# Removal of waits judged redundant from the TensorE job scheduler of the decoder layer's first part (PSUM bank ring and operand waits)

A Trainium2 kernel in raw Bass, reviewed for correctness before it was run.

## The reference

~~~python
import numpy as np
import jax
import jax.numpy as jnp
def _softmax(x, axis=-1):
    return jax.nn.softmax(x, axis=axis)
def _gelu(x):
    return jax.nn.gelu(x, approximate=True)
def _silu(x):
    return jax.nn.silu(x)
def _sigmoid(x):
    return jax.nn.sigmoid(x)
def _layernorm(x, axis=-1, eps=1e-05):
    m = jnp.mean(x, axis=axis, keepdims=True)
    v = jnp.var(x, axis=axis, keepdims=True)
    return (x - m) / jnp.sqrt(v + eps)
def _scatter_add(tgt, idx, src, axis=0):
    return tgt.at[idx].add(src)
def _segment_sum(src, seg, n):
    return jax.ops.segment_sum(src, seg, n)
kernel_name = 'mk_decoder_postln_d1_seqx_r4_5c9d6a'
def setup_inputs(seed: int=0):
    np.random.seed(seed)
    _w = jnp.asarray
    def _rec_inputs():
        import jax
        import jax.numpy as jnp
        _rk = jax.random.key(seed)
        x = -0.0002928 + 1 * jax.random.normal(jax.random.fold_in(_rk, 1), (16, 256, 256), jnp.float32)
        _lenS = 256 - jax.random.randint(jax.random.fold_in(_rk, 7), (16,), 0, max(1, 256 // 4) + 1, jnp.int32)
        _lenS2 = 77 - jax.random.randint(jax.random.fold_in(_rk, 8), (16,), 0, max(1, 77 // 4) + 1, jnp.int32)
        _ctx_1024P = jax.random.normal(jax.random.fold_in(_rk, 11), (16, 16, 256), jnp.float32)
        _ctx_1024c = jax.random.dirichlet(jax.random.fold_in(_rk, 511), 0.3 * jnp.ones((16,), jnp.float32), (16, 77))
        _ctx_1024t = jnp.einsum('bsk,bkd->bsd', _ctx_1024c, _ctx_1024P)
        _ctx_1024t = _ctx_1024t * jax.lax.rsqrt(jnp.mean(jnp.square(_ctx_1024t)) + 1e-12) * 0.953939
        ctx_1024 = -1.39393e-06 + 0.999914 * (_ctx_1024t + 0.3 * jax.random.normal(jax.random.fold_in(_rk, 611), (16, 77, 256), jnp.float32))
        return (x, ctx_1024)
    x, ctx_1024 = _rec_inputs()
    def _L0_attn_setup():
        import jax, jax.numpy as jnp
        import numpy as np
        import math
        NUM_HEADS = 16
        SEGMENT_SIZE = 128
        DILATION = 2
        def hilbert_map(seq_len: int) -> np.ndarray:
            if seq_len <= 64:
                return np.arange(seq_len, dtype=np.int64)
            g = int(math.ceil(math.sqrt(seq_len)))
            fm = np.zeros(seq_len, dtype=np.int64)
            idx = 0
            for row in range(g):
                cols = range(g) if row % 2 == 0 else range(g - 1, -1, -1)
                for col in cols:
                    lp = row * g + col
                    if lp < seq_len and idx < seq_len:
                        fm[lp] = idx
                        idx += 1
            return fm
        key = jax.random.key(seed)
        k1, k2, k3 = jax.random.split(key, 3)
        B, S, D = (2, 2048, 256)
        x = jax.random.normal(k1, (B, S, D), dtype=jnp.float32)
        W_qkv = jax.random.normal(k2, (D, 3 * D), dtype=jnp.float32) * 0.02
        W_out = jax.random.normal(k3, (D, D), dtype=jnp.float32) * 0.02
        return {'x': x, 'W_qkv': W_qkv, 'W_out': W_out}
    _L0_attn_all = _L0_attn_setup()
    _L0_attn_in = {k: v for k, v in _L0_attn_all.items() if k in ('W_qkv', 'W_out')}
    del _L0_attn_all
    def _L0_xattn_setup():
        import jax, jax.numpy as jnp
        import numpy as np
        H = 16
        D_MODEL = 256
        D_K = D_MODEL // H
        key = jax.random.key(seed)
        ks = jax.random.split(key, 11)
        B, S = (2, 512)
        scale = 1.0 / np.sqrt(D_MODEL)
        inp = {'query': jax.random.normal(ks[0], (B, S, D_MODEL), dtype=jnp.float32), 'key': jax.random.normal(ks[1], (B, S, D_MODEL), dtype=jnp.float32), 'value': jax.random.normal(ks[2], (B, S, D_MODEL), dtype=jnp.float32), 'Wq': jax.random.normal(ks[3], (D_MODEL, D_MODEL), dtype=jnp.float32) * scale, 'bq': jnp.zeros((D_MODEL,), dtype=jnp.float32), 'Wk': jax.random.normal(ks[4], (D_MODEL, D_MODEL), dtype=jnp.float32) * scale, 'bk': jnp.zeros((D_MODEL,), dtype=jnp.float32), 'Wv': jax.random.normal(ks[5], (D_MODEL, D_MODEL), dtype=jnp.float32) * scale, 'bv': jnp.zeros((D_MODEL,), dtype=jnp.float32), 'Wo': jax.random.normal(ks[6], (D_MODEL, D_MODEL), dtype=jnp.float32) * scale, 'bo': jnp.zeros((D_MODEL,), dtype=jnp.float32)}
        return inp
    _L0_xattn_all = _L0_xattn_setup()
    _L0_xattn_in = {k: v for k, v in _L0_xattn_all.items() if k in ('Wq', 'bq', 'Wk', 'bk', 'Wv', 'bv', 'Wo', 'bo')}
    del _L0_xattn_all
    def _L0_ffn_setup():
        import jax, jax.numpy as jnp
        import numpy as np
        B, S, D, E, F = (2, 512, 256, 14, 512)
        key = jax.random.key(seed)
        k = jax.random.split(key, 4)
        h = jax.random.normal(k[0], (B, S, D), dtype=jnp.float32)
        router_w = jax.random.normal(k[1], (D, E), dtype=jnp.float32) * 0.02
        w1 = jax.random.uniform(k[2], (E, D, F), dtype=jnp.float32, minval=-1.0, maxval=1.0) * float(np.sqrt(6.0 / D))
        w2 = jax.random.uniform(k[3], (E, F, D), dtype=jnp.float32, minval=-1.0, maxval=1.0) * float(np.sqrt(6.0 / F))
        b1 = jnp.zeros((E, F), dtype=jnp.float32)
        b2 = jnp.zeros((E, D), dtype=jnp.float32)
        return {'h': h, 'router_w': router_w, 'w1': w1, 'b1': b1, 'w2': w2, 'b2': b2}
    _L0_ffn_all = _L0_ffn_setup()
    _L0_ffn_in = {k: v for k, v in _L0_ffn_all.items() if k in ('router_w', 'w1', 'b1', 'w2', 'b2')}
    del _L0_ffn_all
    return {'x': x, 'ctx_1024': ctx_1024, 'L0_attn_W_qkv': _L0_attn_in['W_qkv'], 'L0_attn_W_out': _L0_attn_in['W_out'], 'L0_xattn_Wq': _L0_xattn_in['Wq'], 'L0_xattn_bq': _L0_xattn_in['bq'], 'L0_xattn_Wk': _L0_xattn_in['Wk'], 'L0_xattn_bk': _L0_xattn_in['bk'], 'L0_xattn_Wv': _L0_xattn_in['Wv'], 'L0_xattn_bv': _L0_xattn_in['bv'], 'L0_xattn_Wo': _L0_xattn_in['Wo'], 'L0_xattn_bo': _L0_xattn_in['bo'], 'L0_ffn_router_w': _L0_ffn_in['router_w'], 'L0_ffn_w1': _L0_ffn_in['w1'], 'L0_ffn_b1': _L0_ffn_in['b1'], 'L0_ffn_w2': _L0_ffn_in['w2'], 'L0_ffn_b2': _L0_ffn_in['b2']}
def reference(x, ctx_1024, L0_attn_W_qkv, L0_attn_W_out, L0_xattn_Wq, L0_xattn_bq, L0_xattn_Wk, L0_xattn_bk, L0_xattn_Wv, L0_xattn_bv, L0_xattn_Wo, L0_xattn_bo, L0_ffn_router_w, L0_ffn_w1, L0_ffn_b1, L0_ffn_w2, L0_ffn_b2):
    import jax
    import jax.numpy as jnp
    def _L0_attn_ref(x, W_qkv, W_out):
        import jax, jax.numpy as jnp
        import numpy as np
        import math
        NUM_HEADS = 16
        SEGMENT_SIZE = 128
        DILATION = 2
        def hilbert_map(seq_len: int) -> np.ndarray:
            if seq_len <= 64:
                return np.arange(seq_len, dtype=np.int64)
            g = int(math.ceil(math.sqrt(seq_len)))
            fm = np.zeros(seq_len, dtype=np.int64)
            idx = 0
            for row in range(g):
                cols = range(g) if row % 2 == 0 else range(g - 1, -1, -1)
                for col in cols:
                    lp = row * g + col
                    if lp < seq_len and idx < seq_len:
                        fm[lp] = idx
                        idx += 1
            return fm
        B, S, Dm = x.shape
        H, Dh = (NUM_HEADS, Dm // NUM_HEADS)
        seg, dil = (SEGMENT_SIZE, DILATION)
        scale = Dh ** (-0.5)
        qkv = (x @ W_qkv).reshape(B, S, 3, H, Dh)
        q = jnp.transpose(qkv[:, :, 0], (0, 2, 1, 3))
        k = jnp.transpose(qkv[:, :, 1], (0, 2, 1, 3))
        v = jnp.transpose(qkv[:, :, 2], (0, 2, 1, 3))
        m = jnp.asarray(hilbert_map(S))
        q, k, v = (q[:, :, m], k[:, :, m], v[:, :, m])
        nseg = S // seg
        qs = q.reshape(B, H, nseg, seg, Dh)
        ks = k.reshape(B, H, nseg, seg, Dh)[:, :, :, ::dil]
        vs = v.reshape(B, H, nseg, seg, Dh)[:, :, :, ::dil]
        scores = jnp.einsum('bhnqd,bhnkd->bhnqk', qs, ks) * scale
        attn = jax.nn.softmax(scores, axis=-1)
        out = jnp.einsum('bhnqk,bhnkd->bhnqd', attn, vs).reshape(B, H, S, Dh)
        inv = jnp.argsort(m)
        out = out[:, :, inv]
        out = jnp.transpose(out, (0, 2, 1, 3)).reshape(B, S, Dm)
        return out @ W_out
    def _L0_xattn_ref(query, key, value, Wq, bq, Wk, bk, Wv, bv, Wo, bo):
        import jax, jax.numpy as jnp
        import numpy as np
        H = 16
        D_MODEL = 256
        D_K = D_MODEL // H
        B, S, _ = query.shape
        def proj(x, W, b):
            y = jnp.einsum('bsd,ed->bse', x, W) + b
            return y.reshape(B, -1, H, D_K).transpose(0, 2, 1, 3)
        q = proj(query, Wq, bq)
        k = proj(key, Wk, bk)
        v = proj(value, Wv, bv)
        scores = jnp.einsum('bhqd,bhkd->bhqk', q, k) / jnp.sqrt(jnp.float32(D_K))
        p = jax.nn.softmax(scores, axis=-1)
        ctx = jnp.einsum('bhqk,bhkd->bhqd', p, v)
        ctx = ctx.transpose(0, 2, 1, 3).reshape(B, S, H * D_K)
        out = jnp.einsum('bsd,ed->bse', ctx, Wo) + bo
        return out
    def _L0_ffn_ref(h, router_w, w1, b1, w2, b2):
        import jax, jax.numpy as jnp
        import numpy as np
        B, S, D, E, F = (2, 512, 256, 14, 512)
        Bb, Ss, Dd = h.shape
        x = h.reshape(-1, Dd)
        logits = x @ router_w
        assignments = jnp.argmax(logits, axis=-1)
        probs = jax.nn.softmax(logits, axis=-1)
        weights = jnp.take_along_axis(probs, assignments[:, None], axis=1)[:, 0]
        hid = jnp.einsum('nd,edf->nef', x, w1) + b1
        hid = jax.nn.gelu(hid, approximate=False)
        all_out = jnp.einsum('nef,efd->ned', hid, w2) + b2
        sel = jnp.take_along_axis(all_out, assignments[:, None, None], axis=1)[:, 0, :]
        moe_out = (sel * weights[:, None]).reshape(Bb, Ss, Dd)
        return moe_out
    x = _layernorm(x + _L0_attn_ref(x, L0_attn_W_qkv, L0_attn_W_out), axis=-1)
    x = _layernorm(x + _L0_xattn_ref(x, ctx_1024, ctx_1024, L0_xattn_Wq, L0_xattn_bq, L0_xattn_Wk, L0_xattn_bk, L0_xattn_Wv, L0_xattn_bv, L0_xattn_Wo, L0_xattn_bo), axis=-1)
    x = _layernorm(x + _L0_ffn_ref(x, L0_ffn_router_w, L0_ffn_w1, L0_ffn_b1, L0_ffn_w2, L0_ffn_b2), axis=-1)
    return x
_drawn_inputs = setup_inputs
def setup_inputs(seed=0):
    import zlib
    import numpy as np
    out = dict(_drawn_inputs(seed))
    spreads = {'L0_xattn_bq': (0.0, 0.1),
     'L0_xattn_bk': (0.0, 0.8),
     'L0_xattn_bv': (0.0, 0.1),
     'L0_xattn_bo': (0.0, 0.1),
     'L0_ffn_b1': (0.0, 0.668),
     'L0_ffn_b2': (0.0, 0.665)}
    factors = {'L0_attn_W_qkv': 2.84, 'L0_attn_W_out': 2.678}
    for name, (base, spread) in spreads.items():
        noise = np.random.default_rng([zlib.crc32(name.encode()), seed]).standard_normal(out[name].shape)
        drawn = base * np.exp(spread * noise) if base else spread * noise
        out[name] = jnp.asarray(drawn.astype(out[name].dtype))
    for name, factor in factors.items():
        out[name] = (out[name] * factor).astype(out[name].dtype)
    return out
~~~

## The kernel before

This version passed the check below.

Parts that the change does not touch are left out, as marked.

~~~python
from contextlib import ExitStack
import concourse.bass as bass
import numpy as np
from concourse import mybir
P = 128
F32 = mybir.dt.float32
U32 = mybir.dt.uint32
I32 = mybir.dt.int32
ALU = mybir.AluOpType
ACT = mybir.ActivationFunctionType
AX = mybir.AxisListType.X
EPS = 1e-5
class Signal:
    def __init__(self, sem, per, unit=1):
        self.sem, self.per, self.unit = sem, per, unit
    def at(self, b, k=None):
        k = self.per - 1 if k is None else k
        return (b * self.per + (k + 1)) * self.unit
def wait(eng, sig, b, k=None):
    if isinstance(b, int) and b < 0:
        return
    eng.wait_ge(sig.sem, sig.at(b, k))
def decoder_layer(nc, x, ctx_in, w_qkv, w_out, wq, bq, wk, bk, wv, bv, wo, bo, router_w, w1, b1, w2, b2, out):
    B, S, D = x.shape
    K2 = ctx_in.shape[1]
    E, _, F = w1.shape
    H = 16
    DH = D // H
    SEG = 128
    NSEG = S // SEG
    KEYS = SEG // 2
    KC = D // P
    FC = F // P
    HH = H // KC
    RT = 2
    RROWS, RH = P // RT, HH // RT
    NT = B * S // P
    TPB = S // P
    NTILE = NT + E - 1
    LIST = B * S
    LIST_ROWS = E * LIST + (E - 1) * P
    RW = 64
    SCALE = float(DH) ** -0.5
    CH = -(-HH * K2 // P)
    LASTROWS = HH * K2 - (CH - 1) * P
# ... lines 46 to 50 left out
    with ExitStack() as top:
        def alloc(stack, name, shape, dt=F32):
            return stack.enter_context(nc.sbuf_tensor(name, shape, dt))
        def psum(name, shape):
            return top.enter_context(nc.psum_tensor(name, shape, F32))
        def signal(name, per, unit=1):
            return Signal(top.enter_context(nc.semaphore(name)), per, unit)
# ... lines 58 to 100 left out
        with ExitStack() as part1:
# ... lines 102 to 114 left out
            xres = sb1("xres", [P, TPB, D])
            xT = sb1("xT", [P, KC, S])
            xkT = sb1("xkT", [P, KC, NSEG, KEYS])
            qT = sb1("qT", [P, KC, S])
# ... lines 119 to 137 left out
            x1r = sb1("x1r", [P, TPB, D])
            x1T = sb1("x1T", [P, KC, S])
            qxT = sb1("qxT", [P, KC, S])
            ctx_s = sb1("ctx_s", [P, D])
            ctxT = sb1("ctxT", [P, KC, K2])
            vT3 = sb1("vT3", [P, KC, 3, K2])
            kxT = sb1("kxT", [P, KC, K2])
            kxblk = sb1("kxblk", [P, KC, RH, K2])
            vX = sb1("vX", [P, CH, KC, 64])
            x2s = sb1("x2s", [P, TPB, D])
            x2T = sb1("x2T", [P, KC, S])
        fill = x2T[:].rearrange("p c s -> p (c s)")
        assert LIST_ROWS % P == 0
        w_raw = [qxT, oTx, x1r, x2s]
        XR = 6
        SLOTS_AHEAD, ROWS_AHEAD = 4, 3
# ... lines 154 to 170 left out
        lists = nc.dram_tensor("token_lists", (LIST_ROWS, 2), F32, kind="Internal").ap()
        x2_dram = nc.dram_tensor("x2_rows", (B * S, D), F32, kind="Internal").ap()
# ... lines 173 to 182 left out
        carried = signal("carried", 1)
        x_loaded = signal("x_loaded", 1, 16)
        xres_loaded = signal("xres_loaded", 1, 16)
        ctx_loaded = signal("ctx_loaded", 1, 16)
        experts_loaded = signal("experts_loaded", 2, 16)
        x2_stored = [signal(f"x2_stored{t}", 1, 16) for t in range(TPB)]
        UN = {"a": 2, "x": 4}
# ... lines 190 to 200 left out
        JN = {"xT": 2, "q": 2, "k": 1, "v": 2, "oa": 2, "x1T": 2, "ctxT": 1, "kx": 1, "qx": 2, "vT": 1, "vx": 2, "ox": 2,
              "x2T": 2, "rt": 1, "rk": 1}
        computed = {j: signal(f"computed_{j}", n) for j, n in JN.items()}
        taken = {j: signal(f"taken_{j}", n) for j, n in JN.items()}
        kblk_made = signal("kblk_made", 1)
        kxblk_made = signal("kxblk_made", 1)
# ... lines 207 to 212 left out
        STAGES = ("max", "less_max", "is_max", "weigh", "first", "count", "onehot", "count_tile", "gate_sum", "gate",
# ... lines 214 to 217 left out
        entered = [signal(f"entered{t}", 1, 16) for t in range(TPB)]
        part1_signals = [routed, gate_exp_done, token_stepped, x_loaded, xres_loaded,
                         ctx_loaded, *x2_stored, kblk_made, kxblk_made, x1r_made]
        for group in (sc_done, pT_done, pv_done, max_done, sub_done, exp_done, sum_done, rec_done, pT_copied,
                      scaled, o_taken, computed, taken, stats_done, mean_done, eps_added, rstd_done, ln_done):
            part1_signals += group.values()
        dve2 = signal("dve2", 1)
# ... lines 225 to 229 left out
        plan_spread = signal("plan_spread", 1)
        plan_ready = signal("plan_ready", 1)
        f_names = ("xgT_done", "xgT_copied", "h_done", "w1_copied_act", "w1_copied_dve",
                   "gelu_done", "y_done",
                   "bias_added", "res_done", "st3_done", "mv3_done", "ve3_done", "rs3_done", "ln3_done")
        f = {n: signal(n, 1) for n in f_names}
        gathered = [signal(f"gathered{m}", 1, 16) for m in range(XR)]
        b2_loaded = [signal(f"b2_loaded{m}", 1, 16) for m in range(XR)]
        slots_loaded = [signal(f"slots_loaded{m}", 1, 16) for m in range(XR)]
        stored = [signal(f"stored{m}", 1, 16) for m in range(XR)]
        def wait_ring(eng, ring, g, m, behind=0):
            wait(eng, ring[(m - behind) % XR], g + (m - behind) // XR)
        def exists(b):
            return not isinstance(b, int) or 0 <= b < B
        MB = 3
        JOBS = [
            [("ctxT", 0, 2), ("kx", 0, 2), ("ox", 0, 3), ("vT", 0, 2), ("x1T", 1, 2)],
            [("qx", 0, 2), ("qx", 1, 2), ("vx", 0, 2)],
            [("x2T", 0, 3), ("vx", 1, 2), ("ox", 1, 3)],
            [("oa", 0, 1), ("xT", 0, 0), ("xT", 1, 0)],
            [("k", 0, 0), ("rk", 0, 4), ("oa", 1, 1), ("v", 0, 0), ("q", 0, 0), ("q", 1, 0)],
            [("x2T", 1, 3), ("v", 1, 0), ("x1T", 0, 1), ("rt", 0, 3)],
        ]
        PE_ORDER = [
            ("job", "scores", "attend", "probT", "job"),
            ("scores", "attend", "probT"),
            ("attend", "probT", "scores"),
            ("attend", "scores", "probT"),
            ("attend", "probT", "scores", "job"),
            ("attend", "probT", "scores", "job"),
        ]
        ACT_ORDER = [
            ("job", "take_o", "probT", "job", "exp", "job"),
            ("take_o", "gate_exp", "probT", "job", "job", "exp", "job", "job"),
            ("probT", "take_o", "exp", "job", "job", "job"),
            ("take_o", "probT", "job", "job", "job", "exp", "job"),
            ("take_o", "probT", "job", "job", "exp", "job", "job"),
            ("probT", "take_o", "job", "job", "exp", "job", "job"),
        ]
        DVE_ORDER = [
            ("sum", "route", "reciprocal", "max", "route", "route", "less_max", "layernorm11", "job", "stats20", "mean20"),
            ("sum", "route", "reciprocal", "max", "route", "less_max", "layernorm20", "job"),
            ("sum", "route", "reciprocal", "max", "route", "less_max", "job", "job", "stats21", "mean21"),
            ("sum", "route", "reciprocal", "max", "route", "less_max", "job", "job", "stats10", "mean10"),
            ("sum", "reciprocal", "layernorm10", "max", "route", "less_max", "job", "job", "job", "stats11", "mean11"),
            ("layernorm21", "sum", "route", "reciprocal", "max", "route", "less_max"),
        ]
        POOL_ORDER = [
            ("rstd11", "scale"),
            ("rstd20", "scale", "kxblk"),
            ("scale",),
            ("scale", "x1r"),
            ("rstd10", "rstd21", "scale"),
            ("kblk", "scale", "enter"),
        ]
        FLAT = [j for step in JOBS for j in step]
        assert len(FLAT) % MB == 0
        UNITS = [("a", 0), ("a", 1), ("x", 0), ("x", 1), ("x", 2), ("x", 3)]
        LAG = {"a": 1, "x": 2}
        LAST_LAG = 4
        def job_before(n, i):
            for back in range(MB, 4 * len(FLAT), MB):
                m, it = (n - back) % len(FLAT), i + (n - back) // len(FLAT)
                if exists(it - FLAT[m][2]):
                    return FLAT[m][0], FLAT[m][1], it - FLAT[m][2]
            return None
        def unit_at(n, i):
            it = i + n // 6
            kind, k = UNITS[n % 6]
            return kind, k, it - LAG[kind], (n % 6) % 2
        def unit_before(n, i, by):
            for back in range(by, 24, by):
                u = unit_at(n - back, i)
                if exists(u[2]):
                    return u[:3]
            return None
        def wait_for(eng, signals, event):
            if event is not None:
                wait(eng, signals[event[0]], event[2], event[1])
        V_CHUNKS = [range(0, 3), range(3, CH)]
        def v_dims(ch):
            lo = 32 * G0[ch] // 64 * 64
            return lo, 32 * G0[ch] + 64
        def v_column(n, ch, h):
            k = 0 if ch in V_CHUNKS[0] else 1
            width = lambda c: v_dims(c)[1] - v_dims(c)[0]
            return sum(KC * width(c) for c in V_CHUNKS[k] if c < ch) + h * width(ch)
        def bank_of(n):
            return ps_m[:, n % MB, 0:256]
        def norm_of(what):
            return int(what[-2]), int(what[-1])
        def norm_batch(which, s, i):
            return i - (3 if which == 2 else 1 if s >= 3 else 2)
        def step_of(order, step, i, mine=lambda job: True):
            start = sum(len(s) for s in JOBS[:step])
            jobs = [(n, job, k, lag) for n, (job, k, lag) in enumerate(JOBS[step], start) if mine(job)]
            places = list(order) + ["job"] * (len(jobs) - order.count("job"))
            for what in places:
                if what != "job":
                    yield what, None
                elif jobs:
                    n, job, k, lag = jobs.pop(0)
                    if exists(i - lag):
                        yield what, (n, job, k, i - lag)
        block = top.enter_context(nc.Block())
        out_rows = out.rearrange("b s d -> (b s) d")
        def tail_of_part1(eng):
            for sig in part1_signals:
                eng.wait_ge(sig.sem, sig.at(B - 1))
        N_LOADS = 7
        def for_tiles(eng, one, extra):
            for j in range(NTILE + extra):
                one(j, j // XR, j % XR)
        def w1_copy(eng, copy, c, name, j, m):
            e = eng.value_load(e_i[0:1, j:j + 1], min_val=0, max_val=E - 1)
            wait(eng, f["h_done"], j - 2)
            copy(w1b[:, m % 2, c, :], w1s[:, bass.ds(e, 1), c, :].rearrange("p a f -> p (a f)")).then_inc(
                f[name].sem, 1)
        def every_batch(eng, iteration):
            for i in range(B + LAST_LAG):
                iteration(eng, i)
        def settled(eng):
            eng.sem_inc(carried.sem, 1)
        def sp_iteration(sp, i):
            p, a, c, z = i, i - 1, i - 2, i - 3
            if exists(a):
                wait(sp, taken["oa"], a - 1, 1)
                sp.dma_start(xres[:], x_tiles(a)).then_inc(xres_loaded.sem, 16)
                wait(sp, computed["ctxT"], a - 1)
                sp.dma_start(ctx_s[0:K2, :], row_of(ctx_in, a)).then_inc(ctx_loaded.sem, 16)
            if exists(z):
# ... lines 361 to 363 left out
                sp.dma_start(x2_tile(z, 1), x2s[:, 1, :]).then_inc(x2_stored[1].sem, 16)
            if not isinstance(i, int) or i < B - 1:
                sp.wait_ge(computed["xT"].sem, computed["xT"].at(p))
                sp.dma_start(xs[:], x_tiles(p + 1)).then_inc(x_loaded.sem, 16)
        def row_of(t, b):
            if isinstance(b, int):
# ... lines 370 to 389 left out
        def _(sp):
            def load(dst, src):
                sp.dma_start(dst, src).then_inc(w_loaded.sem, 16)
            sp.dma_start(xs[:], x_tiles(0)).then_inc(x_loaded.sem, 16)
            sp.dma_start(wqkv_s[:], w_qkv.rearrange("(c p) n -> p c n", p=P)).then_inc(qkv_loaded.sem, 16)
            for n, w in enumerate((wq, wk, wv, wo)):
# ... lines 396 to 434 left out
        def pe_scores(pe, n, i):
            kind, k, b, par = unit_at(n, i)
            if not exists(b):
                return
            wait_for(pe, sub_done, unit_before(n, i, 1))
            if kind == "a":
                if b == 0:
                    pe.wait_ge(taken["q"].sem, taken["q"].at(b))
                if k == 0:
                    pe.wait_ge(kblk_made.sem, kblk_made.at(b))
                for h in range(KC):
                    for r in range(RT):
                        rows = slice(r * RROWS, (r + 1) * RROWS)
                        last = nc.tensor.matmul(ps_s[:, r, h * RH * KEYS:(h + 1) * RH * KEYS],
                                                qT[rows, h, k * SEG:(k + 1) * SEG],
                                                kblk[rows, h, k].rearrange("p h k -> p (h k)"), start=True, stop=True)
            else:
                if k == 0:
                    pe.wait_ge(taken["qx"].sem, taken["qx"].at(b))
                    pe.wait_ge(kxblk_made.sem, kxblk_made.at(b))
                t, h = k // 2, k % 2
                for r in range(RT):
                    rows = slice(r * RROWS, (r + 1) * RROWS)
                    last = nc.tensor.matmul(ps_s[:, r, 0:RH * K2], qxT[rows, h, t * P:(t + 1) * P],
                                            kxblk[rows, h].rearrange("p h k -> p (h k)"),
                                            start=True, stop=True)
            last.then_inc(sc_done[kind].sem, 1)
        def pe_probT(pe, n, i):
            kind, k, b, par = unit_at(n, i)
            if not exists(b):
                return
            pe.wait_ge(scaled[kind].sem, scaled[kind].at(b, k))
            width = H * KEYS if kind == "a" else HH * K2
            for c in range(-(-width // P)):
                cols = min(P, width - c * P)
                last = transpose(ps_t[0:cols, c // 4, (c % 4) * P:(c % 4) * P + P],
                                 prob[:, n % 3, c * P:c * P + cols])
            last.then_inc(pT_done[kind].sem, 1)
        def pe_attend(pe, n, i):
            kind, k, b, par = unit_at(n, i)
            if not exists(b):
                return
            pe.wait_ge(pT_copied[kind].sem, pT_copied[kind].at(b, k))
            if kind == "a":
                for h in range(KC):
                    for g in range(HH // 2):
                        r, of_row = divmod(g, RH // 2)
                        chunk = (r * KC + h) * (RH // 2) + of_row
                        pair = h * (HH // 2) + g
                        last = nc.tensor.matmul(ps_o[32 * g:32 * g + 32, h * P:(h + 1) * P],
                                                vA[:, k, 32 * pair:32 * pair + 32],
                                                probT[:, par, chunk * P:(chunk + 1) * P], start=True, stop=True)
            else:
                h = k % 2
                for part in range(2):
                    for g in range(HH // 2):
                        c = 2 * g * K2 // P + part
                        rows = LASTROWS if c == CH - 1 else P
                        off = 32 * (g - G0[c])
                        last = nc.tensor.matmul(ps_o[32 * g:32 * g + 32, 0:P], vX[0:rows, c, h, off:off + 32],
                                                probT[0:rows, par, c * P:(c + 1) * P],
                                                start=(part == 0), stop=(part == 1))
            last.then_inc(pv_done[kind].sem, 1)
        def pe_job(pe, n, job, k, b, i):
            dst = bank_of(n)
            wait_for(pe, taken, job_before(n, i))
            def project(lhs, rhs, dst=dst, width=D):
                for c in range(KC):
                    last = nc.tensor.matmul(dst[:, 0:width], lhs(c), rhs(c), start=(c == 0), stop=(c == KC - 1))
                return last
            cols = slice(k * P, (k + 1) * P)
            if job == "xT":
                pe.wait_ge(x_loaded.sem, x_loaded.at(b))
                for c in range(KC):
                    last = transpose(dst[:, c * P:(c + 1) * P], xs[:, k, c * P:(c + 1) * P])
            elif job == "x1T":
                pe.wait_ge(ln_done[1].sem, ln_done[1].at(b, k))
                for c in range(KC):
                    last = transpose(dst[:, c * P:(c + 1) * P], x1[:, k, c * P:(c + 1) * P])
            elif job == "x2T":
                pe.wait_ge(ln_done[2].sem, ln_done[2].at(b, k))
                for c in range(KC):
                    last = transpose(dst[:, c * P:(c + 1) * P], x2s[:, k, c * P:(c + 1) * P])
            elif job == "ctxT":
                pe.wait_ge(ctx_loaded.sem, ctx_loaded.at(b))
                for c in range(KC):
                    last = nc.tensor.transpose(dst[:, c * P:c * P + K2], ctx_s[0:K2, c * P:(c + 1) * P],
                                               ident[0:K2, 0:K2])
            elif job == "q":
                pe.wait_ge(taken["xT"].sem, taken["xT"].at(b))
                last = project(lambda c: wqkv_s[:, c, cols], lambda c: xT[:, c, :])
            elif job == "k":
                pe.wait_ge(taken["xT"].sem, taken["xT"].at(b))
                for h in range(KC):
                    last = project(lambda c: wqkv_s[:, c, D + h * P:D + (h + 1) * P],
                                   lambda c: xkT[:, c].rearrange("p s k -> p (s k)"), dst[:, h * P:], P)
            elif job == "v":
                pe.wait_ge(taken["xT"].sem, taken["xT"].at(b))
                for c in range(KC):
                    heads = wqkv_s[:, c, 2 * D:3 * D].rearrange("p (g o d) -> p g o d", o=2, d=DH)
                    for o in range(2):
                        last = nc.tensor.matmul(dst[o * KEYS:(o + 1) * KEYS, 0:P], xkT[:, c, k, :], heads[:, :, o, :],
                                                start=(c == 0), stop=(c == KC - 1))
            elif job == "oa":
                pe.wait_ge(o_taken["a"].sem, o_taken["a"].at(b, k))
                last = project(lambda c: oTa[:, c, cols], lambda c: wout_s[:, c, :])
            elif job == "qx":
                pe.wait_ge(taken["x1T"].sem, taken["x1T"].at(b))
                last = project(lambda c: wT[:, 0, c, cols], lambda c: x1T[:, c, :])
            elif job == "kx":
                pe.wait_ge(taken["ctxT"].sem, taken["ctxT"].at(b))
                for h in range(KC):
                    last = project(lambda c: wT[:, 1, c, h * P:(h + 1) * P],
                                   lambda c: ctxT[:, c, :], dst[:, h * P:], K2)
            elif job == "vT":
                pe.wait_ge(taken["ctxT"].sem, taken["ctxT"].at(b))
                for h in range(KC):
                    last = project(lambda c: wT[:, 2, c, h * P:(h + 1) * P], lambda c: ctxT[:, c, :], dst[:, h * P:], K2)
            elif job == "vx":
                pe.wait_ge(taken["vT"].sem, taken["vT"].at(b))
                settled(pe)
                for ch in V_CHUNKS[k]:
                    off = ch * P % K2
                    lo, hi = v_dims(ch)
                    for h in range(KC):
                        at = v_column(n, ch, h)
                        last = nc.tensor.transpose(ps_m[:, n % MB, at:at + hi - lo],
                                                   vT3[lo:hi, h].rearrange("p r k -> p (r k)")[:, off:off + P],
                                                   ident[lo:hi, lo:hi])
            elif job == "ox":
                pe.wait_ge(o_taken["x"].sem, o_taken["x"].at(b, 2 * k + 1))
                last = project(lambda c: oTx[:, c, cols], lambda c: wT[:, 3, c, :])
            elif job == "rt":
                pe.wait_ge(taken["x2T"].sem, taken["x2T"].at(b))
                for t in range(TPB):
                    last = project(lambda c: x2T[:, c, t * P:(t + 1) * P], lambda c: router_s[:, c, :],
                                   dst[:, t * RW:], RW)
            elif job == "rk":
                pe.wait_ge(routed.sem, routed.at(b, STAGES.index("count_tile")))
                nc.tensor.matmul(dst[:, 0:RW], tri[:], onehot[:], start=True, stop=False)
                last = nc.tensor.matmul(dst[:, 0:RW], ones[:], before[:], start=False, stop=True)
            last.then_inc(computed[job].sem, 1)
        def pe_weights(pe, s):
            if s == 0:
                pe.wait_ge(square_loaded.sem, square_loaded.at(0))
                pe.wait_ge(w_loaded.sem, 16 * N_LOADS)
                for job in ("xT", "q", "k", "v"):
                    pe.wait_ge(taken[job].sem, taken[job].at(0))
                for n in range(4):
                    for c in range(KC):
                        for r in range(KC):
                            last = transpose(w_banks[n][:, c * D + r * P:c * D + (r + 1) * P],
                                             w_raw[n][:, r, c * P:(c + 1) * P])
                last = nc.tensor.transpose(ps_m[:, 1, 0:E * FC], oTa[0:E * FC, 0, 0:P], ident[0:E * FC, 0:E * FC])
                last.then_inc(squares_done.sem, 1)
            elif s == 1:
                pe.wait_ge(wT_drained.sem, 1)
                for c in range(KC):
                    last = nc.tensor.matmul(ps_m[:, 2, 0:D], bv_s[:, c:c + 1].to_broadcast([P, P]), wT[:, 3, c, :],
                                            start=(c == 0), stop=(c == KC - 1))
                last.then_inc(wT_ready.sem, 1)
            elif s == 2:
                pe.wait_ge(consts_ready.sem, 1)
                pe.wait_ge(bo_ready.sem, 1)
        def pe_iteration(pe, i):
            for s in range(6):
                for what, job in step_of(PE_ORDER[s], s, i):
                    if what == "scores":
                        pe_scores(pe, s, i)
                    elif what == "probT":
                        pe_probT(pe, s - 2, i)
                    elif what == "attend":
                        pe_attend(pe, s - 3, i)
                    else:
                        pe_job(pe, *job, i)
                if isinstance(i, int) and i == 1:
                    pe_weights(pe, s)
        @block.tensor
        def _(pe):
            pe.wait_ge(ident_made.sem, 1)
            pe.wait_ge(qkv_loaded.sem, qkv_loaded.at(0))
# ... lines 616 to 661 left out
        def act_probT(act, n, i):
            kind, k, b, par = unit_at(n, i)
            if not exists(b):
                return
            act.wait_ge(pT_done[kind].sem, pT_done[kind].at(b, k))
# ... lines 667 to 672 left out
        def act_take_o(act, n, i):
            kind, k, b, par = unit_at(n, i)
            if not exists(b):
                return
            act.wait_ge(pv_done[kind].sem, pv_done[kind].at(b, k))
# ... lines 678 to 684 left out
        def act_exp(act, n, i):
            kind, k, b, par = unit_at(n, i)
            if not exists(b):
                return
            width = H * KEYS if kind == "a" else HH * K2
# ... lines 690 to 692 left out
        def act_take(act, n, job, k, b):
# ... lines 694 to 696 left out
            cols = slice(k * P, (k + 1) * P)
            if job == "xT":
                nc.scalar.copy(xT[:, :, cols], pair)
                grid = pair.rearrange("p c (r o k e) -> p c r o k e", o=2, k=8, e=2)
                dst = xkT[:, :, k].rearrange("p c (r o k) -> p c r o k", o=2, k=8)
# ... lines 702 to 707 left out
            elif job == "v":
# ... lines 709 to 711 left out
                for o in range(2):
                    rows = slice(o * KEYS, (o + 1) * KEYS)
                    last = nc.scalar.copy(dst[rows, :, o, :], src[rows, 0:P].rearrange("p (g d) -> p g d", d=DH))
            elif job == "x1T":
                last = nc.scalar.copy(x1T[:, :, cols], pair)
            elif job == "ctxT":
                last = nc.scalar.copy(ctxT[:], pair[:, :, 0:K2])
            elif job == "vT":
                for h in range(KC):
                    last = nc.scalar.copy(vT3[:, h], pair[:, h, None, 0:K2].to_broadcast([P, 3, K2]))
            elif job == "kx":
                for c in range(KC):
                    last = nc.scalar.activation(kxT[:, c, :], pair[:, c, 0:K2], ACT.Identity, bias=bk_s[:, c:c + 1])
            elif job == "qx":
                last = nc.scalar.activation(qxT[:, k, :], src, ACT.Identity, bias=bq_s[:, k:k + 1])
            elif job == "x2T":
                last = nc.scalar.copy(x2T[:, :, cols], pair)
            elif job == "rt":
                last = nc.scalar.copy(logits[:], src[:, 0:TPB * RW].rearrange("p (t e) -> p t e", t=TPB)[:, :, 0:E])
            last.then_inc(taken[job].sem, 1)
        BY_DVE = ("oa", "ox", "vx", "rk")
        def act_gate_exp(act, b):
            if not exists(b):
                return
            act.wait_ge(routed.sem, routed.at(b, STAGES.index("less_max")))
# ... lines 737 to 746 left out
        def act_iteration(act, i):
            for s in range(6):
                for what, job in step_of(ACT_ORDER[s], s, i, lambda j: j not in BY_DVE):
                    if what == "probT":
                        act_probT(act, s - 2, i)
# ... lines 752 to 794 left out
        def dve_max(dve, n, i):
            kind, k, b, par = unit_at(n, i)
            if not exists(b):
                return
            s, p, _, m, mb = unit_views(kind, par, n % 3)
            dve.wait_ge(sc_done[kind].sem, sc_done[kind].at(b, k))
            nc.vector.tensor_reduce(m, s, axis=AX, op=ALU.max).then_inc(max_done[kind].sem, 1)
        def dve_less_max(dve, n, i):
            kind, k, b, par = unit_at(n, i)
            if not exists(b):
                return
            s, p, _, m, mb = unit_views(kind, par, n % 3)
            dve.wait_ge(max_done[kind].sem, max_done[kind].at(b, k))
            nc.vector.tensor_tensor(p, s, mb, ALU.subtract).then_inc(sub_done[kind].sem, 1)
        def dve_sum(dve, n, i):
            kind, k, b, par = unit_at(n, i)
            if not exists(b):
                return
            heads, width = (H, KEYS) if kind == "a" else (HH, K2)
# ... lines 814 to 817 left out
        def dve_reciprocal(dve, n, i):
            kind, k, b, par = unit_at(n, i)
            if not exists(b):
                return
            heads = H if kind == "a" else HH
            dve.wait_ge(sum_done[kind].sem, sum_done[kind].at(b, k))
            nc.vector.reciprocal(rden[:, par, 0:heads], den[:, par, 0:heads]).then_inc(rec_done[kind].sem, 1)
        def dve_take(dve, n, job, k, b):
            src = bank_of(n)
            dve.wait_ge(computed[job].sem, computed[job].at(b, k))
            if job == "vx":
                wait(dve, pv_done["x"], b - 1)
                runs = [[0, 1], [2]] if k == 0 else [[3, 4]]
                for run in runs:
# ... lines 832 to 834 left out
                    last = nc.vector.tensor_tensor(vX[:, run[0]:run[0] + m], values[:, :, :, skip:skip + 64],
                                                   vmask[:, run[0]:run[0] + m, None, :].to_broadcast([P, m, KC, 64]),
                                                   ALU.mult)
                last.then_inc(taken[job].sem, 1)
                return
            if job == "rk":
                nc.vector.tensor_copy(rank[:], src[:, 0:TPB * E].rearrange("p (t e) -> p t e", t=TPB)).then_inc(
                    taken[job].sem, 1)
                return
            which = 1 if job == "oa" else 2
            s = sums(which, k)
            if job == "oa":
                if k == 0:
                    dve.wait_ge(xres_loaded.sem, xres_loaded.at(b))
                add = xres[:, k, :]
            else:
                add = x1r[:, k, :]
            nc.vector.tensor_tensor(s[:], src, add, ALU.add).then_inc(taken[job].sem, 1)
        def dve_stats(dve, which, k, b):
            if not exists(b):
                return
            wait(dve, taken["oa" if which == 1 else "ox"], b, k)
            nc.vector.bn_stats(st[:, 2 * (which - 1) + k, :], sums(which, k)[:]).then_inc(stats_done[which].sem, 1)
        def dve_mean(dve, which, k, b):
            if not exists(b):
                return
            q = 2 * (which - 1) + k
# ... lines 862 to 865 left out
        def dve_layernorm(dve, which, k, b):
            if not exists(b):
                return
            q = 2 * (which - 1) + k
# ... lines 870 to 877 left out
        def dve_route(dve, stage, b):
            if not exists(b):
                return
            n = STAGES.index(stage)
            if n == 0:
                dve.wait_ge(taken["rt"].sem, taken["rt"].at(b))
                wait(dve, routed, b - 1)
            else:
# ... lines 886 to 913 left out
            elif stage == "pick":
                dve.wait_ge(taken["rk"].sem, taken["rk"].at(b))
                last = nc.vector.tensor_tensor(rank[:], rank[:], hot, ALU.mult)
            elif stage == "place":
# ... lines 918 to 949 left out
        def _(dve):
# ... lines 951 to 983 left out
            def one(j, g, m):
# ... lines 985 to 1003 left out
                if two_back:
                    wait(dve, f["res_done"], j - 2)
                    nc.vector.bn_stats(st3[:, q, :], ys[:, q, :]).then_inc(f["st3_done"].sem, 1)
                    wait(dve, f["st3_done"], j - 2)
                    settled(dve)
                    nc.vector.bn_aggr(mv3[:, q, :], st3[:, q, :]).then_inc(f["mv3_done"].sem, 1)
                    wait(dve, f["mv3_done"], j - 2)
# ... lines 1011 to 1015 left out
        def pool_rstd(pool, which, k, b):
            if not exists(b):
                return
            q = 2 * (which - 1) + k
# ... lines 1020 to 1024 left out
        def pool_scale(pool, n, i):
            kind, k, b, par = unit_at(n, i)
            if not exists(b):
                return
            heads, width = (H, KEYS) if kind == "a" else (HH, K2)
# ... lines 1030 to 1033 left out
        def pool_kxblk(pool, b):
            if not exists(b):
                return
            pool.wait_ge(taken["kx"].sem, taken["kx"].at(b))
            for h in range(KC):
                last = nc.gpsimd.tensor_tensor(kxblk[:, h], kxT[:, h, None, :].to_broadcast([P, RH, K2]),
                                               kmask[:, :, None].to_broadcast([P, RH, K2]), ALU.mult)
            last.then_inc(kxblk_made.sem, 1)
        def pool_x1r(pool, b):
            if not exists(b):
                return
            pool.wait_ge(ln_done[1].sem, ln_done[1].at(b))
            nc.gpsimd.tensor_tensor(x1r[:], x1[:], bo_s[:, None, :].to_broadcast([P, TPB, D]),
                                    ALU.add).then_inc(x1r_made.sem, 1)
        def pool_kblk(pool, b):
            if not exists(b):
                return
            pool.wait_ge(taken["k"].sem, taken["k"].at(b))
            for h in range(KC):
                last = nc.gpsimd.tensor_tensor(
# ... lines 1054 to 1078 left out
        def pool_enter(pool, b):
            if not exists(b):
                return
            if isinstance(b, int) and b == 0:
                pool.sem_inc(token_stepped.sem, 1)
            else:
                for t in range(TPB):
                    wait(pool, entered[t], b - 1)
                settled(pool)
                nc.gpsimd.tensor_tensor(member_no, member_no, batch_step[:], ALU.add).then_inc(
                    token_stepped.sem, 1)
            for t in range(TPB):
                pool.wait_ge(routed.sem, routed.at(b))
                pool.wait_ge(token_stepped.sem, token_stepped.at(b))
                settled(pool)
                nc.gpsimd.indirect_dma_start(lists, bass.IndirectOffsetOnAxis(ap=place_i[:, t:t + 1], axis=0),
                                             member[:, t, :], None, bounds_check=LIST_ROWS - 1,
                                             oob_is_err=False).then_inc(entered[t].sem, 16)
        @block.gpsimd
        def _(pool):
# ... lines 1099 to 1148 left out
            def gather(j, g, m):
# ... lines 1150 to 1152 left out
                wait_ring(pool, slots_loaded, g, m)
                settled(pool)
                nc.gpsimd.indirect_dma_start(xg[:, m, :], None, x2_dram,
                                             bass.IndirectOffsetOnAxis(ap=slots_no[:, j, 0:1], axis=0),
                                             bounds_check=B * S - 1, oob_is_err=False).then_inc(gathered[m].sem, 16)
            def one(j, g, m):
                if j + ROWS_AHEAD < NTILE:
                    gather(j + ROWS_AHEAD, g + (m + ROWS_AHEAD) // XR, (m + ROWS_AHEAD) % XR)
                if j >= 4:
                    r = (m - 4) % XR
                    wait_ring(pool, stored, g, m, 4 + XR)
                    wait(pool, f["ln3_done"], j - 4)
                    settled(pool)
                    nc.gpsimd.indirect_dma_start(out_rows,
                                                 bass.IndirectOffsetOnAxis(ap=slots_no[:, j - 4, 0:1], axis=0),
                                                 yo[:, r, :], None, bounds_check=B * S - 1,
                                                 oob_is_err=False).then_inc(stored[r].sem, 16)
                if 2 <= j <= NTILE + 1:
                    q = (m - 2) % 2
                    wait(pool, f["ve3_done"], j - 2)
                    wait(pool, f["ln3_done"], j - 4)
                    settled(pool)
                    nc.gpsimd.tensor_tensor(rs3[:, q:q + 1], ve3[:, q:q + 1], neg_half[:], ALU.pow).then_inc(
                        f["rs3_done"].sem, 1)
# ... lines 1177 to 1181 left out
_INS = ["x", "ctx_1024", "L0_attn_W_qkv", "L0_attn_W_out", "L0_xattn_Wq", "L0_xattn_bq", "L0_xattn_Wk",
        "L0_xattn_bk", "L0_xattn_Wv", "L0_xattn_bv", "L0_xattn_Wo", "L0_xattn_bo", "L0_ffn_router_w", "L0_ffn_w1",
        "L0_ffn_b1", "L0_ffn_w2", "L0_ffn_b2"]
def kernel(**inputs):
# ... lines 1186 to 1189 left out
    for name in _INS:
        a = np.ascontiguousarray(inputs[name])
        arrays[f"in_{name}"] = a
        args.append(nc.dram_tensor(f"in_{name}", a.shape, mybir.dt.from_np(a.dtype), kind="ExternalInput").ap())
    shape = inputs["x"].shape
    args.append(nc.dram_tensor("out", shape, mybir.dt.float32, kind="ExternalOutput").ap())
# ... lines 1196 to 1199 left out
~~~

## The change

The change thins the semaphore waits that TensorE executes in `pe_job`. A new set `RING_HELD` names the jobs whose wait for the previous occupant of their `ps_m` bank is already implied by another wait TensorE has made, so the ring wait is skipped for them. Operand waits that repeat an earlier one of the same batch (`xT`, `q`, `v`, `vT`, second `qx`, `vx`) are dropped as well. The schedule, buffers and arithmetic stay as they were.

~~~diff
--- before.py
+++ after.py
@@ -286,8 +286,9 @@
         assert len(FLAT) % MB == 0
         UNITS = [("a", 0), ("a", 1), ("x", 0), ("x", 1), ("x", 2), ("x", 3)]
         LAG = {"a": 1, "x": 2}
         LAST_LAG = 4
+        RING_HELD = {("kx", 0), ("oa", 0), ("oa", 1), ("ox", 0), ("qx", 0), ("rk", 0), ("vx", 0), ("vx", 1), ("x2T", 0)}
         def job_before(n, i):
             for back in range(MB, 4 * len(FLAT), MB):
                 m, it = (n - back) % len(FLAT), i + (n - back) // len(FLAT)
                 if exists(it - FLAT[m][2]):
@@ -496,16 +497,18 @@
                                                 start=(part == 0), stop=(part == 1))
             last.then_inc(pv_done[kind].sem, 1)
         def pe_job(pe, n, job, k, b, i):
             dst = bank_of(n)
-            wait_for(pe, taken, job_before(n, i))
+            if (job, k) not in RING_HELD:
+                wait_for(pe, taken, job_before(n, i))
             def project(lhs, rhs, dst=dst, width=D):
                 for c in range(KC):
                     last = nc.tensor.matmul(dst[:, 0:width], lhs(c), rhs(c), start=(c == 0), stop=(c == KC - 1))
                 return last
             cols = slice(k * P, (k + 1) * P)
             if job == "xT":
-                pe.wait_ge(x_loaded.sem, x_loaded.at(b))
+                if k == 0:
+                    pe.wait_ge(x_loaded.sem, x_loaded.at(b))
                 for c in range(KC):
                     last = transpose(dst[:, c * P:(c + 1) * P], xs[:, k, c * P:(c + 1) * P])
             elif job == "x1T":
                 pe.wait_ge(ln_done[1].sem, ln_done[1].at(b, k))
@@ -520,17 +523,15 @@
                 for c in range(KC):
                     last = nc.tensor.transpose(dst[:, c * P:c * P + K2], ctx_s[0:K2, c * P:(c + 1) * P],
                                                ident[0:K2, 0:K2])
             elif job == "q":
-                pe.wait_ge(taken["xT"].sem, taken["xT"].at(b))
                 last = project(lambda c: wqkv_s[:, c, cols], lambda c: xT[:, c, :])
             elif job == "k":
                 pe.wait_ge(taken["xT"].sem, taken["xT"].at(b))
                 for h in range(KC):
                     last = project(lambda c: wqkv_s[:, c, D + h * P:D + (h + 1) * P],
                                    lambda c: xkT[:, c].rearrange("p s k -> p (s k)"), dst[:, h * P:], P)
             elif job == "v":
-                pe.wait_ge(taken["xT"].sem, taken["xT"].at(b))
                 for c in range(KC):
                     heads = wqkv_s[:, c, 2 * D:3 * D].rearrange("p (g o d) -> p g o d", o=2, d=DH)
                     for o in range(2):
                         last = nc.tensor.matmul(dst[o * KEYS:(o + 1) * KEYS, 0:P], xkT[:, c, k, :], heads[:, :, o, :],
@@ -538,22 +539,20 @@
             elif job == "oa":
                 pe.wait_ge(o_taken["a"].sem, o_taken["a"].at(b, k))
                 last = project(lambda c: oTa[:, c, cols], lambda c: wout_s[:, c, :])
             elif job == "qx":
-                pe.wait_ge(taken["x1T"].sem, taken["x1T"].at(b))
+                if k == 0:
+                    pe.wait_ge(taken["x1T"].sem, taken["x1T"].at(b))
                 last = project(lambda c: wT[:, 0, c, cols], lambda c: x1T[:, c, :])
             elif job == "kx":
                 pe.wait_ge(taken["ctxT"].sem, taken["ctxT"].at(b))
                 for h in range(KC):
                     last = project(lambda c: wT[:, 1, c, h * P:(h + 1) * P],
                                    lambda c: ctxT[:, c, :], dst[:, h * P:], K2)
             elif job == "vT":
-                pe.wait_ge(taken["ctxT"].sem, taken["ctxT"].at(b))
                 for h in range(KC):
                     last = project(lambda c: wT[:, 2, c, h * P:(h + 1) * P], lambda c: ctxT[:, c, :], dst[:, h * P:], K2)
             elif job == "vx":
-                pe.wait_ge(taken["vT"].sem, taken["vT"].at(b))
-                settled(pe)
                 for ch in V_CHUNKS[k]:
                     off = ch * P % K2
                     lo, hi = v_dims(ch)
                     for h in range(KC):
~~~

## The check

The check is the build for the chip, then a run in the instruction-level simulator with its race detector on. The run must end, and the outputs must be finite and agree with the reference within bounds. The ways it can end:

A. it passes
B. a data race: two accesses to the same memory (SBUF, PSUM or DRAM) that nothing orders, a PSUM bank conflict among them
C. a semaphore race: a wait that different increments can meet, or an increment or clear that is not ordered with a wait and can change what the wait sees
D. deadlock or hang: instructions wait on each other for ever, whether the build finds the cycle, the simulator stops, or the run times out
E. NaN or inf turns up in an output or on the way
F. wrong values: finite, but they differ from the reference by more than the check allows
G. a read of memory that was never written or still holds another tile's data, or an access out of bounds
H. the build refuses the kernel: no space, an operand or instruction that the hardware rules do not allow, or a check of the builder such as low-precision accumulation
I. the chip stops the program with an error

## The review, before the run

Only TensorE waits and its `settled(pe)` increment of `carried` change, so shapes, dtypes, numerics, the other increments and initialisation are as in the version that passed. Fewer waits with the other increments unchanged cannot deadlock. Nothing shown waits on `carried`, so dropping `settled(pe)` is harmless. What is left is ordering.

**Operand waits**
- `xT` 1 directly follows `xT` 0, which waits for `x_loaded`. Safe.
- `q` and `v` come after `k` of the same batch, which keeps `taken["xT"]`. Safe.
- `vT` comes after `kx`, which waits for `taken["ctxT"]`. Safe.
- `qx` 1 comes after `qx` 0. Safe.
- `vx` reads `vT3`. ScalarE takes step 0 in the order ctxT, kx, vT, x1T1. `qx` 0 waits for x1T1, so vT has been taken. Safe.

**Ring waits**

`FLAT` has 24 jobs and bank = n % 3. The predecessors are:
- `kx` (1) after x1T0 of the last trip: ScalarE took it before ctxT, which `kx` awaits. Safe.
- `ox` 0 (2) after rt, or v0 at i=3: ScalarE took either before the `take_o` that `o_taken["x"]` reports. Safe.
- `vx` 0 (7) after x1T1: covered by `qx` 0's wait. Safe.
- `vx` 1 (9) after qx1: scores of (x,0) in step 2 wait for `taken["qx"]`. Safe.
- `x2T` 0 (8) after qx0: same wait. At i=18 the predecessor is ox0, which VectorE takes before layernorm20. Safe.
- `oa` 0 (11) after x2T0, qx0 (i=2) or v0 (i=1): ScalarE takes each before step 3's `take_o`. The bias matmul in bank 2 at i=1 is closed by `bo_ready`. Safe.
- `rk` (15) after xT0: `k` waits for it. At i=16 and 17 the predecessor is vx1, taken in VectorE step 2, before `count_tile` in step 3. At i=18 and 19 it is the previous rk. Safe.
- `oa` 1 (16) after xT1: `k` again. At i=16 it is ox1 (VectorE step 2); step 4's scores wait for `sub_done` of unit 3, from VectorE step 3. Safe.

**`qx` 0 (n=5, bank 2): least trusted**

Its predecessor is ox0 (n=2), which is in `BY_DVE`. VectorE reads the bank in `nc.vector.tensor_tensor(s[:], src, add, ALU.add)`. VectorE step 0 ends `"less_max", "layernorm11", "job", "stats20", "mean20"`, so the ox0 read comes after both less_max and layernorm11.

TensorE waits before `qx` 0 in step 1:
- Scores of unit 1 wait for `sub_done` of unit 0. That less_max is two places before the ox0 read.
- Attend of unit -2 waits for `pT_copied`, from ScalarE step 0.
- ProbT of unit -1 waits for `scaled`. It rests on a reciprocal early in VectorE step 0. Pool's `rstd20`, which would prove ox0 taken, belongs to Pool step 1.
- `qx` 0 waits for `taken["x1T"]`, hence layernorm11 of the same step. That is one place before the ox0 read.

None of these reaches the ox0 read. The removed wait was `taken["ox"]` at 2(i-3)+1, for example 1 at i=3. It was the only edge from this read to the matmul that overwrites bank 2 with `start=True`. Both jobs exist for i=3 to 17, so the pair is unordered 15 times.

In time VectorE probably finishes first, because x1T1 still needs two transposes and a ScalarE copy. The values may therefore be right, but a detector that follows semaphore order should report a PSUM read against a PSUM write. The PSUM page of the Trainium skill also says that a TensorE write and a VectorE access to one bank and quadrant at once is an error.

The doubt is in the left-out dispatch. If VectorE's less_max in step s handled unit s-1, or Pool's scale in step s handled unit s-2, the edge would exist. The orders argue against both: `rstd20` and `rstd10` stand before `scale`, which suits scale of unit s-1. A less_max of unit s-1 would make VectorE stall on ox0.

Chances: A 0.19, B 0.75, C 0.01, D 0.01, E 0.005, F 0.02, G 0.005, H 0.005, I 0.005.
Forecast: B

## The result

The version failed with a data race.

~~~text
PsumBankConflict: PSUM bank conflict (core 0): PE WRITE(ps_m) and the earlier DVE READ(ps_m) both use PSUM bank 6, partitions 0-31, and nothing orders them: the earlier instruction is DVE instruction #62 and engine PE is only synchronized with DVE instructions through #61. Two engines may not access one 2048-byte PSUM bank within the same 32-partition quadrant at the same time, reads included and whether or not their bytes overlap (here partitions 0-127 on DVE and 0-127 on PE): the bank is one single-ported RAM per partition and the hardware does not arbitrate. On trn2 the NEFF runs to completion and NRT reports TRAINIUM_NC_ERROR_TYPE_PSUM_COLLISION (NRT_EXEC_COMPLETED_WITH_ERR, code 1004), a colliding read can return corrupted data and a colliding Activation or DVE write is mostly dropped; measured for every pairing of a PE write, an Activation read or write and a DVE read or write in one block, clean across quadrants and across banks. Order the two with a semaphore wait, or put them on different banks. (neuron-cc's scheduler fences such pairs, in a pass concourse does not run; Tile serializes the accesses to each PSUM bank.)
Prior Instruction I-11587 : DVE TensorTensor wait:S[computed_ox]>=1 out=[dt.float32@sum2_set:[[256, 128], [1, 256]]] in=[dt.float32@ps_m_set+1024:[[1536, 128], [1, 256]], dt.float32@x1r_set:[[512, 128], [1, 256]]] op=AluOpType.add  update:S[taken_ox]++1
Current Instruction I-2068 :  PE Matmult wait:S[taken_x1T]>=4 out=[dt.float32@ps_m_set+1024:[[1536, 128], [1, 256]]] in=[dt.float32@x1T_set:[[512, 128], [1, 256]], dt.float32@wT_set:[[2048, 128], [1, 128]]] start_tensor_calc=True stop_tensor_calc=False tile_size=(128, 128) tile_position=(0, 0) 
~~~

## The repair

A later version passed the same check. Against the failing version:

~~~diff
--- before.py
+++ after.py
@@ -281,19 +281,20 @@
             ("scale", "x1r"),
             ("rstd10", "rstd21", "scale"),
             ("kblk", "scale", "enter"),
         ]
         FLAT = [j for step in JOBS for j in step]
         assert len(FLAT) % MB == 0
         UNITS = [("a", 0), ("a", 1), ("x", 0), ("x", 1), ("x", 2), ("x", 3)]
         LAG = {"a": 1, "x": 2}
         LAST_LAG = 4
-        RING_HELD = {("kx", 0), ("oa", 0), ("oa", 1), ("ox", 0), ("qx", 0), ("rk", 0), ("vx", 0), ("vx", 1), ("x2T", 0)}
+        RING_HELD = {("kx", 0), ("oa", 0), ("oa", 1), ("ox", 0), ("qx", 1), ("rk", 0), ("rt", 0), ("vT", 0), ("vx", 0), ("vx", 1),
+                     ("x2T", 0)}
         def job_before(n, i):
             for back in range(MB, 4 * len(FLAT), MB):
                 m, it = (n - back) % len(FLAT), i + (n - back) // len(FLAT)
                 if exists(it - FLAT[m][2]):
                     return FLAT[m][0], FLAT[m][1], it - FLAT[m][2]
             return None
         def unit_at(n, i):
             it = i + n // 6
             kind, k = UNITS[n % 6]
~~~

## Why

**The fault.** The set `RING_HELD` contains `("qx", 0)`. For that job, `if (job, k) not in RING_HELD:` skips `wait_for(pe, taken, job_before(n, i))`. In `FLAT`, `qx` 0 is job 5 and `ox` 0 is job 2. With `MB = 3`, both use `ps_m[:, 2]`. The skipped wait was on `taken["ox"]`, which the VectorE read of the bank increments itself: `nc.vector.tensor_tensor(s[:], src, add, ALU.add).then_inc(taken[job].sem, 1)`.

**The trip.** The prior instruction waits for `computed_ox` at 1. That is `at(0, 0)`, so batch 0, k 0, and with lag 3 it belongs to i = 3. The current instruction waits for `taken_x1T` at 4. That is `at(1)` with two increments per batch, so batch 1, and with lag 2 it is also i = 3. Both operands lie at `ps_m_set+1024` in rows of 1536 floats, which is the third 512-float bank. The tool calls it PSUM bank 6. The matmul has `start_tensor_calc=True` and unoffset `x1T_set` and `wT_set` operands, so it is the first matmul of `qx` 0.

**Why no other wait covers it.** VectorE's order in step 0 ends `"less_max", "layernorm11", "job", "stats20", "mean20"`, and the job at i = 3 is `ox` 0. The strongest remaining chain runs backwards from the matmul:
- `qx` 0 waits for `taken["x1T"]`;
- ScalarE's copy of `x1T` 1 waits for TensorE's transposes;
- those wait for `ln_done[1].at(b, k)`, which is layernorm11 of batch 1.

That instruction comes just before the `ox` add. The tool's numbers fit this, though it does not name #61: the read is DVE instruction #62, and TensorE is synchronized only through #61. The chain ends one instruction short.

The two jobs coexist for i = 3 to 17. The report shows the first conflict only; that the other trips conflict too follows from the unchanged order and is not run.

**The repair.** Taking `("qx", 0)` out of `RING_HELD` restores the wait. `job_before(5, 3)` gives `("ox", 0, 0)`, so TensorE waits for `taken_ox` at 1, which only the add can supply. This is a real edge from the read to the overwrite, so it cures the race and does not merely hide it.

The added entries have nothing to do with the fault. They skip further ring waits whose cover can be read from the code:
- `qx` 1 (job 6) follows `vT` (job 3) in its bank. ScalarE takes `vT` before `x1T` 1, whose take `qx` 0 awaits.
- `vT` (job 3) follows `ctxT` (job 0), whose take `kx` awaits.
- `rt` (job 23) follows `x2T` 1 (job 20), and `rt` awaits `taken["x2T"]`.

The operand waits dropped by the change (`xT` 1, `q`, `v`, `qx` 1, `vT`, `vx`) stay dropped in the passing version, so none of them caused the failure.

**Not settled.** Restoring only the `qx` 0 wait, without the added entries, is not run. Whether the two accesses would overlap in time is not shown, nor whether the failing version's values would have matched.

## On a chip

It could do harm: the PSUM page of the Trainium skill says a TensorE write meeting a VectorE read in one bank and quadrant raises a collision error and that colliding reads mostly return wrong data; the tool message likewise names the collision error and says that a colliding read can return corrupted data. Harm needs the `ox` add to be still pending or running when the matmul writes. By the code the add directly follows layernorm11, while two transposes and a ScalarE copy lie between layernorm11 and `qx` 0, so overlap looks unlikely, but no run on a chip is shown.

## The review in hindsight

The review was right and named the pair, the bank and the trip before the run. The deciding step was to leave ScalarE's order and look at who empties the bank: "Its predecessor is ox0 (n=2), which is in `BY_DVE`". It then placed the strongest remaining wait against that read: layernorm11 is "one place before the ox0 read". The tool's "#62" against "through #61" is that same gap, and the waits at 1 and 4 agree with the review's "for example 1 at i=3".

It kept a doubt about the left-out dispatch, where a different unit for less_max or scale could have supplied the edge. It used the position of `rstd20` and `rstd10` before `scale` to judge that unlikely, and the run agreed. The eight other entries of `RING_HELD` that it closed one by one all remain in the version that passed, as do the dropped operand waits. No real flaw appears.

## What to carry to other kernels

When a wait is removed as implied by another, find the exact instruction that incremented the removed semaphore and follow the surviving waits back to that engine's program order. Where that instruction itself makes the conflicting access, as the `ox` add does, the cover holds only if the last instruction they reach is that one or a later one; ending one instruction earlier is a race. Look most closely at ring slots whose neighbouring occupants are emptied by different engines, since a wait on ScalarE's progress says nothing by itself about VectorE's. Order PSUM accesses by bank and quadrant, reads included, even when the timing makes a collision look unlikely.
